# Two alternating PSUM banks for the attention logits, with the output projection moved onto one bank

A Trainium2 kernel in raw Bass, reviewed for correctness before it was run.

## The reference

~~~python
import numpy as np
import jax
import jax.numpy as jnp
def _softmax(x, axis=-1):
    return jax.nn.softmax(x, axis=axis)
def _gelu(x):
    return jax.nn.gelu(x, approximate=True)
def _silu(x):
    return jax.nn.silu(x)
def _sigmoid(x):
    return jax.nn.sigmoid(x)
def _layernorm(x, axis=-1, eps=1e-05):
    m = jnp.mean(x, axis=axis, keepdims=True)
    v = jnp.var(x, axis=axis, keepdims=True)
    return (x - m) / jnp.sqrt(v + eps)
def _scatter_add(tgt, idx, src, axis=0):
    return tgt.at[idx].add(src)
def _segment_sum(src, seg, n):
    return jax.ops.segment_sum(src, seg, n)
kernel_name = 'mk_xattn_ffn_d1_seqx_r8_18c863'
def setup_inputs(seed: int=0):
    np.random.seed(seed)
    _w = jnp.asarray
    def _rec_inputs():
        import jax
        import jax.numpy as jnp
        _rk = jax.random.key(seed)
        x = 7.22e-05 + 1 * jax.random.normal(jax.random.fold_in(_rk, 1), (8, 128, 512), jnp.float32)
        _lenS = 128 - jax.random.randint(jax.random.fold_in(_rk, 7), (8,), 0, max(1, 128 // 4) + 1, jnp.int32)
        _lenS2 = 128 - jax.random.randint(jax.random.fold_in(_rk, 8), (8,), 0, max(1, 128 // 4) + 1, jnp.int32)
        _ctx_4096P = jax.random.normal(jax.random.fold_in(_rk, 11), (8, 16, 512), jnp.float32)
        _ctx_4096c = jax.random.dirichlet(jax.random.fold_in(_rk, 511), 0.3 * jnp.ones((16,), jnp.float32), (8, 128))
        _ctx_4096t = jnp.einsum('bsk,bkd->bsd', _ctx_4096c, _ctx_4096P)
        _ctx_4096t = _ctx_4096t * jax.lax.rsqrt(jnp.mean(jnp.square(_ctx_4096t)) + 1e-12) * 0.953939
        ctx_4096 = 4.13588e-05 + 0.999923 * (_ctx_4096t + 0.3 * jax.random.normal(jax.random.fold_in(_rk, 611), (8, 128, 512), jnp.float32))
        _validS = jnp.arange(128)[None, :] < _lenS[:, None]
        _validS2 = jnp.arange(128)[None, :] < _lenS2[:, None]
        _causal = jnp.tril(jnp.ones((128, 128), dtype=bool))
        mask_1x1xSxS2_bk0 = jnp.logical_not(jnp.broadcast_to(_validS2[0:1, None, None, :], (1, 1, 128, 128)))
        return (x, ctx_4096, mask_1x1xSxS2_bk0)
    x, ctx_4096, mask_1x1xSxS2_bk0 = _rec_inputs()
    def _L0_xattn_setup():
        import jax, jax.numpy as jnp
        import numpy as np
        B, T, D_MODEL = (1, 256, 512)
        NUM_Q_HEADS, NUM_KV_HEADS, KEY_SIZE = (32, 8, 128)
        ATTN_MULT = 0.08838834764831845
        MAX_ATTN_VAL = 30.0
        def rotate_half(x):
            x1, x2 = jnp.split(x, 2, axis=-1)
            return jnp.concatenate((-x2, x1), axis=-1)
        def apply_rope(x):
            b, t, h, d = x.shape
            exponents = jnp.arange(0, d, 2, dtype=jnp.float32)
            inv_freq = 1.0 / 10000.0 ** (exponents / d)
            pos = jnp.arange(t, dtype=jnp.float32)
            phase = pos[:, None] * inv_freq[None, :]
            phase = jnp.tile(phase, (1, 2))[None, :, None, :]
            return (x * jnp.cos(phase) + rotate_half(x) * jnp.sin(phase)).astype(x.dtype)
        key = jax.random.key(seed)
        ks = jax.random.split(key, 8)
        query = jax.random.normal(ks[0], (B, T, D_MODEL), dtype=jnp.float32)
        kk = jax.random.normal(ks[1], (B, T, D_MODEL), dtype=jnp.float32)
        vv = jax.random.normal(ks[2], (B, T, D_MODEL), dtype=jnp.float32)
        mask = jnp.tril(jnp.ones((T, T), dtype=bool))[None, None, :, :]
        s = 0.02
        Wq = jax.random.normal(ks[3], (D_MODEL, NUM_Q_HEADS * KEY_SIZE), dtype=jnp.float32) * s
        Wk = jax.random.normal(ks[4], (D_MODEL, NUM_KV_HEADS * KEY_SIZE), dtype=jnp.float32) * s
        Wv = jax.random.normal(ks[5], (D_MODEL, NUM_KV_HEADS * KEY_SIZE), dtype=jnp.float32) * s
        Wo = jax.random.normal(ks[6], (NUM_Q_HEADS * KEY_SIZE, D_MODEL), dtype=jnp.float32) * s
        return {'query': query, 'key': kk, 'value': vv, 'mask': mask, 'Wq': Wq, 'Wk': Wk, 'Wv': Wv, 'Wo': Wo}
    _L0_xattn_all = _L0_xattn_setup()
    _L0_xattn_in = {k: v for k, v in _L0_xattn_all.items() if k in ('Wq', 'Wk', 'Wv', 'Wo')}
    del _L0_xattn_all
    def _L0_ffn_setup():
        import jax, jax.numpy as jnp
        import numpy as np
        NF4_CODE = jnp.array([-1.0, -0.6961928009986877, -0.5250730514526367, -0.39491748809814453, -0.28444138169288635, -0.18477343022823334, -0.09105003625154495, 0.0, 0.07958029955625534, 0.16093020141124725, 0.24611230194568634, 0.33791524171829224, 0.44070982933044434, 0.5626170039176941, 0.7229568362236023, 1.0], dtype=jnp.float32)
        BLOCKSIZE = 64
        def nf4_quant_dequant(w):
            shape = w.shape
            flat = w.reshape(-1, BLOCKSIZE)
            absmax = jnp.max(jnp.abs(flat), axis=1, keepdims=True)
            normalized = flat / jnp.where(absmax == 0, 1.0, absmax)
            bounds = (NF4_CODE[:-1] + NF4_CODE[1:]) * 0.5
            idx = jnp.searchsorted(bounds, normalized)
            return (NF4_CODE[idx] * absmax).reshape(shape)
        key = jax.random.key(seed)
        k1, k2, k3, kx = jax.random.split(key, 4)
        D, H = (512, 1376)
        scale = 0.02
        w1 = jax.random.normal(k1, (H, D), jnp.float32) * scale
        w2 = jax.random.normal(k2, (H, D), jnp.float32) * scale
        w3 = jax.random.normal(k3, (D, H), jnp.float32) * scale
        x = jax.random.normal(kx, (2, 256, D), jnp.float32)
        return {'x': x, 'w1': w1, 'w2': w2, 'w3': w3}
    _L0_ffn_all = _L0_ffn_setup()
    _L0_ffn_in = {k: v for k, v in _L0_ffn_all.items() if k in ('w1', 'w2', 'w3')}
    del _L0_ffn_all
    return {'x': x, 'ctx_4096': ctx_4096, 'mask_1x1xSxS2_bk0': mask_1x1xSxS2_bk0, 'L0_xattn_Wq': _L0_xattn_in['Wq'], 'L0_xattn_Wk': _L0_xattn_in['Wk'], 'L0_xattn_Wv': _L0_xattn_in['Wv'], 'L0_xattn_Wo': _L0_xattn_in['Wo'], 'L0_ffn_w1': _L0_ffn_in['w1'], 'L0_ffn_w2': _L0_ffn_in['w2'], 'L0_ffn_w3': _L0_ffn_in['w3']}
def reference(x, ctx_4096, mask_1x1xSxS2_bk0, L0_xattn_Wq, L0_xattn_Wk, L0_xattn_Wv, L0_xattn_Wo, L0_ffn_w1, L0_ffn_w2, L0_ffn_w3):
    import jax
    import jax.numpy as jnp
    def _L0_xattn_ref(query, key, value, mask, Wq, Wk, Wv, Wo):
        import jax, jax.numpy as jnp
        import numpy as np
        B, T, D_MODEL = (1, 256, 512)
        NUM_Q_HEADS, NUM_KV_HEADS, KEY_SIZE = (32, 8, 128)
        ATTN_MULT = 0.08838834764831845
        MAX_ATTN_VAL = 30.0
        def rotate_half(x):
            x1, x2 = jnp.split(x, 2, axis=-1)
            return jnp.concatenate((-x2, x1), axis=-1)
        def apply_rope(x):
            b, t, h, d = x.shape
            exponents = jnp.arange(0, d, 2, dtype=jnp.float32)
            inv_freq = 1.0 / 10000.0 ** (exponents / d)
            pos = jnp.arange(t, dtype=jnp.float32)
            phase = pos[:, None] * inv_freq[None, :]
            phase = jnp.tile(phase, (1, 2))[None, :, None, :]
            return (x * jnp.cos(phase) + rotate_half(x) * jnp.sin(phase)).astype(x.dtype)
        b, t, _ = query.shape
        d = KEY_SIZE
        h, kv_h = (NUM_Q_HEADS, NUM_KV_HEADS)
        g = h // kv_h
        q = (query @ Wq).reshape(b, t, h, d)
        k = (key @ Wk).reshape(b, t, kv_h, d)
        v = (value @ Wv).reshape(b, t, kv_h, d)
        q = apply_rope(q)
        k = apply_rope(k)
        q = q.reshape(b, t, kv_h, g, d)
        logits = jnp.einsum('btkgd,bTkd->bkgtT', q, k).astype(jnp.float32)
        logits = logits * ATTN_MULT
        logits = MAX_ATTN_VAL * jnp.tanh(logits / MAX_ATTN_VAL)
        m = mask[:, :, None, :, :]
        logits = jnp.where(m, logits, -1e+30)
        weights = jax.nn.softmax(logits, axis=-1).astype(query.dtype)
        attn = jnp.einsum('bkgtT,bTkd->btkgd', weights, v)
        attn = attn.reshape(b, t, h * d)
        return attn @ Wo
    def _L0_ffn_ref(x, w1, w2, w3):
        import jax, jax.numpy as jnp
        import numpy as np
        NF4_CODE = jnp.array([-1.0, -0.6961928009986877, -0.5250730514526367, -0.39491748809814453, -0.28444138169288635, -0.18477343022823334, -0.09105003625154495, 0.0, 0.07958029955625534, 0.16093020141124725, 0.24611230194568634, 0.33791524171829224, 0.44070982933044434, 0.5626170039176941, 0.7229568362236023, 1.0], dtype=jnp.float32)
        BLOCKSIZE = 64
        def nf4_quant_dequant(w):
            shape = w.shape
            flat = w.reshape(-1, BLOCKSIZE)
            absmax = jnp.max(jnp.abs(flat), axis=1, keepdims=True)
            normalized = flat / jnp.where(absmax == 0, 1.0, absmax)
            bounds = (NF4_CODE[:-1] + NF4_CODE[1:]) * 0.5
            idx = jnp.searchsorted(bounds, normalized)
            return (NF4_CODE[idx] * absmax).reshape(shape)
        dq1 = nf4_quant_dequant(w1)
        dq2 = nf4_quant_dequant(w2)
        dq3 = nf4_quant_dequant(w3)
        gate = jnp.einsum('bsd,hd->bsh', x, dq1)
        up = jnp.einsum('bsd,hd->bsh', x, dq2)
        h = jax.nn.silu(gate) * up
        return jnp.einsum('bsh,dh->bsd', h, dq3)
    x = x + _L0_xattn_ref(_layernorm(x, axis=-1), ctx_4096, ctx_4096, mask_1x1xSxS2_bk0, L0_xattn_Wq, L0_xattn_Wk, L0_xattn_Wv, L0_xattn_Wo)
    x = x + _L0_ffn_ref(_layernorm(x, axis=-1), L0_ffn_w1, L0_ffn_w2, L0_ffn_w3)
    return x
_drawn_inputs = setup_inputs
def setup_inputs(seed=0):
    import zlib
    import numpy as np
    out = dict(_drawn_inputs(seed))
    spreads = {}
    factors = {}
    for name, (base, spread) in spreads.items():
        noise = np.random.default_rng([zlib.crc32(name.encode()), seed]).standard_normal(out[name].shape)
        drawn = base * np.exp(spread * noise) if base else spread * noise
        out[name] = jnp.asarray(drawn.astype(out[name].dtype))
    for name, factor in factors.items():
        out[name] = (out[name] * factor).astype(out[name].dtype)
    return out
~~~

## The kernel before

This version passed the check below.

Parts that the change does not touch are left out, as marked.

~~~python
import numpy as np
import concourse.bass as bass
import concourse.mybir as mybir
B, S, D = 8, 128, 512
TOK = B * S
KT = D // 128
NKV, G, DH = 8, 4, 128
NQ = NKV * G
HID = 1376
HT = -(-HID // 128)
HLAST = HID - 128 * (HT - 1)
BLK = 64
NFW = 11 * D
CH = 22 * BLK
MULT, CAP = 0.08838834764831845, 30.0
EPS = 1e-5
NF4_CODE = [-1.0, -0.6961928009986877, -0.5250730514526367, -0.39491748809814453, -0.28444138169288635,
            -0.18477343022823334, -0.09105003625154495, 0.0, 0.07958029955625534, 0.16093020141124725,
            0.24611230194568634, 0.33791524171829224, 0.44070982933044434, 0.5626170039176941,
            0.7229568362236023, 1.0]
def nf4_constants():
    code = np.array(NF4_CODE, np.float32)
# ... lines 23 to 30 left out
    assert len(steps) == 15
    return [float(b) for b in bounds], steps
def build(nc, x_d, ctx_t, wk_d, wv_d, wq_d, wo_d, nf_first, nf_rest, mask_t, table_d, out_d):
    from contextlib import ExitStack
    f32, f32r, u8 = mybir.dt.float32, mybir.dt.float32r, mybir.dt.uint8
    ALU, ACT, AX = mybir.AluOpType, mybir.ActivationFunctionType, mybir.AxisListType
    BOUNDS, STEPS = nf4_constants()
    ctx = ExitStack()
    with ctx:
        def sem(name):
            return ctx.enter_context(nc.semaphore(name))
        def sb(name, shape, dt=f32, where=ctx):
            return where.enter_context(nc.sbuf_tensor(name, shape, dt))
# ... lines 44 to 74 left out
        with ExitStack() as ffn:
# ... lines 76 to 82 left out
            wgl = sb("wgl", [128, 2, 2, KT, 128], f32r, ffn)
        kcur = sb("kcur", [128, 2, 512])
        vcur = sb("vcur", [128, B, DH + 1])
        sw = sb("sw", [128, 2, 512])
# ... lines 87 to 100 left out
        vst = sb("vst", [128, 4, 512])
        with ExitStack() as context:
            cth = sb("cth", [128, KT, TOK], f32r, context)
            ctl = sb("ctl", [128, KT, TOK], f32r, context)
        with ExitStack() as loop:
            cs_loop = sb("cs_loop", [128, 2, 2, 512], f32, loop)
        sb("ffn_place", [128, 6144])
        woh1 = sb("woh1", [128, G, D], f32r)
        with ExitStack() as start:
            cs_start = sb("cs_start", [128, 2, 2, 512], f32, start)
        wol1 = sb("wol1", [128, G, D], f32r)
        woh, wol = [woh0, woh1], [wol0, wol1]
        ks_d = nc.dram_tensor("ks_scratch", (NKV, 2, 128, 512), f32, kind="Internal").ap()
        vs_d = nc.dram_tensor("vs_scratch", (NKV, 2, 128, B // 2, DH), f32, kind="Internal").ap()
        dq12 = nc.dram_tensor("dq12_scratch", (128, 2 * NFW), f32, kind="Internal").ap()
        dq3 = nc.dram_tensor("dq3_scratch", (128, NFW), f32, kind="Internal").ap()
        bank = [ctx.enter_context(nc.psum_tensor(f"bank{i}", [128, 512], f32)) for i in range(5)]
        avp = ctx.enter_context(nc.psum_tensor("avp", [128, 2, 512], f32))
        trp = ctx.enter_context(nc.psum_tensor("trp", [128, 512], f32))
        prj, prj2, lgp = [bank[0], bank[1]], [bank[2], bank[3]], bank[4]
        trg = [trp, lgp]
        tab_in, mask_in, x_in = sem("tab_in"), sem("mask_in"), sem("x_in")
        piece_in = [sem(f"piece_in{i}") for i in range(4)]
        early_in = [sem(f"early_in{i}") for i in range(8)]
        piece_hi, piece_lo, piece_lo_dve = sem("piece_hi"), sem("piece_lo"), sem("piece_lo_dve")
        k_out = [sem(f"k_out{i}") for i in range(8)]
        v_out = [sem(f"v_out{i}") for i in range(4)]
        k_in = [sem("k_in0"), sem("k_in1")]
        v_in = [sem("v_in0"), sem("v_in1")]
        nf_in, nf_step, nf_above, nf_out = sem("nf_in"), sem("nf_step"), sem("nf_above"), sem("nf_out")
        consts, masks, mask_count = sem("consts"), sem("masks"), sem("mask_count")
        ln_var, ln_guess, ln_step = sem("ln_var"), sem("ln_guess"), sem("ln_step")
        xn_done, xt_done, xt_hi, xt_lo = sem("xn_done"), sem("xt_done"), sem("xt_hi"), sem("xt_lo")
        proj_done, cs_done, roped = sem("proj_done"), sem("cs_done"), sem("roped")
        swapped = [sem("swapped0"), sem("swapped1")]
        vproj_done, v_copied = sem("vproj_done"), sem("v_copied")
        logits_done, tanh_done, exp_done, weights_done = (sem("logits_done"), sem("tanh_done"), sem("exp_done"),
                                                          sem("weights_done"))
        av_done, recip_done, an_done = sem("av_done"), sem("recip_done"), sem("an_done")
        at_done, at_hi, at_lo = sem("at_done"), sem("at_hi"), sem("at_lo")
        out_done, y_done = sem("out_done"), sem("y_done")
        wt_done, wt_hi, wt_lo = sem("wt_done"), sem("wt_hi"), sem("wt_lo")
        gate_done, silu_done, h_done, h_hi, h_lo = (sem("gate_done"), sem("silu_done"), sem("h_done"), sem("h_hi"),
# ... lines 144 to 150 left out
        NSTEP = NKV * B
        NUNIT = NKV * 2 * G
        AHEAD = 6
        def unit_parts(u):
            return u // 8, u % 8 // 4, u % 4
        NK = 16
        WQ0, WO0 = 24, 28
        NF_STEPS = 20
        def products(ru, slot):
            return (cs_start if ru < NK + AHEAD else cs_loop)[:, slot, :, :]
        def split(eng, n):
            if isinstance(n, int) and n <= WO0:
                wait(eng, piece_lo, (n + 1) // 2)
                wait(eng, piece_lo_dve, n // 2)
            else:
                eng.wait_ge(piece_lo, n - WO0 // 2)
        def source(n):
            if 4 <= n < 12:
                return early[:, n - 4, :], early_in[n - 4], 16
            return stage[:, n % 4, :], piece_in[n % 4], 16 * (1 if n < 4 else n // 4 - 1)
        def parts(n):
            k, c = n % 4, n // 4
            if c in (0, 2):
                return cth[:, k, c * 256:c * 256 + 512], ctl[:, k, c * 256:c * 256 + 512]
            if c < 6:
                i = {1: 0, 3: 1, 4: 0, 5: 1}[c]
                return wch[i][:, k, :], wcl[i][:, k, :]
            return wqh[:, k, :, :].rearrange("p k n -> p (k n)"), wql[:, k, :, :].rearrange("p k n -> p (k n)")
        STAGED = 20
        UNITS = [(0, 0), (1, 0), (0, 1), (1, 1)] + [(t, half) for t in range(2, HT) for half in range(2)]
        def units_of(t):
            return UNITS.index((t, 1)) + 1
        def nf_keys(u):
            return range(9 * (u - 5) // 11, 9 * (u - 4) // 11) if u >= 5 else range(0)
        def nf_values(v):
            if v < 4:
                return 0, range(9 + 6 * v // 4, 9 + 6 * (v + 1) // 4)
            return 1, range(15 * (v - 7) // 9, 15 * (v - 6) // 9) if v >= 7 else range(0)
        def first_query(v):
            return {8: 0, 10: 1, 12: 2, 13: 3, 14: 4, 15: 5}.get(v)
        def nf_ffn(n):
            chunk, m = (10, n - 2) if n < 10 else (11, n - 11)
            return chunk, range(15 * m // 8, 15 * (m + 1) // 8) if 0 <= m < 8 else []
        def nf_head(b, last):
            if last:
                return [[], [0, 1], [2, 3, 4], [5, 6, 7], [8], [9], [10, 11], [12, 13, 14]][b]
            return {0: [], 7: [12, 13, 14]}.get(b, [2 * b - 2, 2 * b - 1])
        def wt_bank(n):
            return prj[n % 2] if n < 2 else trg[n % 2]
        def xt_bank(b):
            return prj[b % 2][:, :] if b < 4 else avp[:, b % 2, :]
        @block.sync
        def _(sp):
            def piece(n, src, slot):
                split(sp, n - 3)
                sp.dma_start(stage[:, slot, :], src).then_inc(piece_in[slot], 16)
            def first_piece(n):
                table, back = [(ctx_t, 0), (wk_d, 4), (ctx_t, 4), (wk_d, 8), (wv_d, 16), (wv_d, 16), (wq_d, WQ0)][n // 4]
                if n >= 12:
                    split(sp, n - 3 if n >= 16 else n - 11)
                dst, arrived, _ = source(n)
                sp.dma_start(dst, table[n - back]).then_inc(arrived, 16)
            def nf_load(src, c):
                wait(sp, nf_above, 15 * c)
                sp.dma_start(nfv[:, :], src).then_inc(nf_in, 16)
            def nf_store(dst, c):
                wait(sp, nf_step, NF_STEPS * c + NF_STEPS)
                sp.dma_start(dst, nfa[:, :]).then_inc(nf_out, 16)
            def swap(ru, slot):
                sp.wait_ge(cs_done, ru + 1)
                wait(sp, roped, ru - 1)
                part = products(ru, slot)
                sp.dma_start(sw[0:64, slot, :], part[64:128, 1, :]).then_inc(swapped[slot], 16)
                sp.dma_start(sw[64:128, slot, :], part[0:64, 1, :]).then_inc(swapped[slot], 16)
            def query_swap(u):
                if u < NUNIT:
# ... lines 227 to 244 left out
            for u in range(2, NK):
                swap(u, u % 2)
                k_store(u - 1)
                if u in (9, 12):
                    for n in (20, 21) if u == 9 else (22, 23):
                        first_piece(n)
            k_store(NK - 1)
            for n in range(24, 28):
                first_piece(n)
            for v in range(16):
# ... lines 255 to 260 left out
                if v == 8:
# ... lines 262 to 265 left out
                    wait(sp, consts, 2)
                    sp.dma_start(kcur[:, 0, :], ks_d[0, 0]).then_inc(k_in[0], 16)
                    sp.dma_start(vcur[:, 0:4, 0:DH], vs_d[0, 0]).then_inc(v_in[0], 16)
                c, b = v // B, v % B
# ... lines 270 to 277 left out
            def head_piece(p):
                kv, i = p // 8, p % 8
                if kv < NKV - 1:
                    src = wq_d[(kv + 1) * 4 + i] if i < 4 else wo_d[(kv + 1) * 4 + i - 4]
                    piece(32 + p, src, p % 4)
            def head(kv):
# ... lines 284 to 286 left out
                if kv > 0:
                    wait(sp, av_done, j)
                    sp.dma_start(vcur[:, 4:8, 0:DH], vs_d[kv, 1]).then_inc(v_in[1], 16)
                nf_store(dq3[:, CH:2 * CH] if kv == 0 else dq12[:, (kv - 1) * CH:kv * CH], kv + 1)
                query_swap(j + AHEAD)
                head_piece(j + 4)
                query_swap(j + AHEAD + 1)
                if not last:
                    wait(sp, logits_done, j + 4)
                    sp.dma_start(kcur[:, 0, :], ks_d[kv + 1, 0]).then_inc(k_in[0], 16)
                head_piece(j + 5)
                query_swap(j + AHEAD + 2)
# ... lines 299 to 307 left out
                if not last:
                    wait(sp, logits_done, j + 8)
                    sp.dma_start(kcur[:, 1, :], ks_d[kv + 1, 1]).then_inc(k_in[1], 16)
                head_piece(j + 9)
                query_swap(j + AHEAD + 6)
                head_piece(j + 10)
                query_swap(j + AHEAD + 7)
                if last:
                    wait(sp, nf_out, 16 * 7)
                    for n in range(4):
                        weights_in(n)
                nf_load(nf_first[:, 3 * CH:4 * CH] if last else nf_rest[:, kv * CH:(kv + 1) * CH], kv + 3)
            def weights_in(n):
                if n < 4:
# ... lines 322 to 324 left out
                sp.dma_start(stage[:, n % 4, :], dq12[:, col:col + D]).then_inc(piece_in[n % 4], 16)
            sp.dma_start(kcur[:, 1, :], ks_d[0, 1]).then_inc(k_in[1], 16)
            sp.dma_start(vcur[:, 4:8, 0:DH], vs_d[0, 1]).then_inc(v_in[1], 16)
            for p in range(3):
# ... lines 329 to 343 left out
            for n in range(HT):
                m = 2 * HT + n
                cols = 128 if n < HT - 1 else HLAST
                wait(sp, wt_done, m - 3)
                sp.dma_start(stage[:, m % 4, :].rearrange("p (i h) -> p i h", i=4)[:, :, 0:cols],
# ... lines 349 to 352 left out
            wait(sp, stored, 16 * B)
        @block.tensor
        def _(pe):
            def three(out, pairs):
                n = len(pairs)
                for i, (wh, wl, mh, ml) in enumerate(pairs):
                    nc.tensor.matmul(out, wh, mh, start=i == 0, stop=False)
                    nc.tensor.matmul(out, wh, ml, start=False, stop=False)
                    last = nc.tensor.matmul(out, wl, mh, start=False, stop=i == n - 1)
                return last
            def transpose4(out, src, p=128):
                for i in range(4):
                    last = nc.tensor.transpose(out[0:p, i * 128:(i + 1) * 128], src(i), tab[:, 2, :])
                return last
            def q_unit(u):
                kv, half, g = unit_parts(u)
                if half == 0:
                    split(pe, WQ0 + g + 1 if kv == 0 else 8 * kv + 25 + g)
                wait(pe, cs_done, NK + u - 1)
                o, cs = prj[u % 2][:, :], slice(half * 512, (half + 1) * 512)
                for k in range(KT):
                    nc.tensor.matmul(o, wqh[:, g, k, :], xh[:, k, cs], start=k == 0, stop=False)
                    nc.tensor.matmul(o, wqh[:, g, k, :], xl[:, k, cs], start=False, stop=False)
                    last = nc.tensor.matmul(o, wql[:, g, k, :], xh[:, k, cs], start=False, stop=k == KT - 1)
                last.then_inc(proj_done, 1)
            def out_unit(j):
                kv, b = j // B, j % B
                if b == 0:
                    split(pe, 8 * kv + 32)
                pe.wait_ge(at_lo, j + 1)
                wait(pe, y_done, j - 1)
                o, slot = prj2[j % 2][:, :], j % 4
                wh, wl = woh[kv % 2], wol[kv % 2]
                for g in range(G):
                    ah, al = ath[:, slot, g * 128:(g + 1) * 128], atl[:, slot, g * 128:(g + 1) * 128]
                    nc.tensor.matmul(o, ah, wh[:, g, :], start=g == 0, stop=False)
                    nc.tensor.matmul(o, ah, wl[:, g, :], start=False, stop=False)
                    last = nc.tensor.matmul(o, al, wh[:, g, :], start=False, stop=g == G - 1)
                last.then_inc(out_done, 1)
            for u in range(NK):
                c, half, kvl = u // 8, u % 8 // 4, u % 4
                if u == 0:
                    split(pe, 8)
                if u == 4:
                    split(pe, 12)
                if u == 8:
                    split(pe, 16)
                wait(pe, cs_done, u - 1)
                cs = slice(half * 512, (half + 1) * 512)
                three(prj[u % 2][:, :], [(wch[c][:, k, kvl * 128:(kvl + 1) * 128], wcl[c][:, k, kvl * 128:(kvl + 1) * 128],
                                          cth[:, k, cs], ctl[:, k, cs]) for k in range(KT)]).then_inc(proj_done, 1)
                if u == 0:
                    pe.wait_ge(masks, 1)
                    pe.wait_ge(consts, 1)
                    nc.tensor.matmul(trp[:, 0:S], ones[:, :], maskf[:, :], start=True, stop=True)\
                        .then_inc(mask_count, 1)
                if 6 <= u < 14:
# ... lines 410 to 412 left out
                    if i == 0:
                        pe.wait_ge(masks, 2)
                        pe.wait_ge(tab_in, 16)
                    transpose4(trp, lambda k: nrm[:, i % 2, k * 128:(k + 1) * 128]).then_inc(xt_done, 1)
            for v in range(16):
                c, b = v // B, v % B
                if v % B == 0:
                    split(pe, 20 + 4 * c)
                wait(pe, v_copied, v - 1)
                bs = slice(b * 128, (b + 1) * 128)
                three(prj2[v % 2][:, :], [(cth[:, k, bs], ctl[:, k, bs], wch[c][:, k, :], wcl[c][:, k, :])
                                          for k in range(KT)]).then_inc(vproj_done, 1)
                u = first_query(v)
                if u is not None:
                    pe.wait_ge(xt_lo, 8)
                    q_unit(u)
            def logits(j):
                kv, h, s = j // B, j % B // 4, j % 4
                if s == 0:
                    pe.wait_ge(roped, NK + 8 * kv + 4 * h + 4)
                    pe.wait_ge(k_in[h], 16 * kv + 16)
                wait(pe, weights_done, j)
                nc.tensor.matmul(lgp[:, :], kcur[:, h, s * 128:(s + 1) * 128],
                                 qT[:, h, :, s * 128:(s + 1) * 128], start=True, stop=True).then_inc(logits_done, 1)
            def weighted_values(j):
                kv, b = j // B, j % B
                pe.wait_ge(weights_done, j + 1)
                if b % 4 == 0:
                    pe.wait_ge(v_in[b // 4], 16 * kv + 16)
                wait(pe, an_done, j)
                for g in range(G):
                    av = nc.tensor.matmul(avp[:, g // 2, (g % 2) * (DH + 1):(g % 2 + 1) * (DH + 1)],
                                          eb[:, b % 2, g * 128:(g + 1) * 128], vcur[:, b, :],
                                          start=True, stop=True)
                av.then_inc(av_done, 1)
            def head(kv):
                last = kv == NKV - 1
                for b in range(B):
                    j = 8 * kv + b
                    weighted_values(j)
                    if j + AHEAD < NUNIT:
                        q_unit(j + AHEAD)
                    if j + 2 < NSTEP:
                        logits(j + 2)
                    pe.wait_ge(an_done, j + 1)
# ... lines 458 to 466 left out
            def weight_transposes(n):
# ... lines 468 to 472 left out
                elif n == 3:
                    pe.wait_ge(weights_done, NKV * B)
                else:
                    pe.wait_ge(wt_lo, n - 1)
                transpose4(wt_bank(n), lambda k: stage[:, n % 4, k * 128:(k + 1) * 128]).then_inc(wt_done, 1)
# ... lines 478 to 490 left out
            def hidden(n, w):
                t, half = UNITS[n]
                cs = slice(half * 512, (half + 1) * 512)
                if w == 0:
# ... lines 495 to 497 left out
                    wait(pe, h_done, n - 1)
                return three((prj, prj2)[w][n % 2][:, :],
                             [(wgh[:, t % 2, w, k, :], wgl[:, t % 2, w, k, :], xh[:, k, cs], xl[:, k, cs])
                              for k in range(KT)])
            hidden(0, 0)
            weight_transposes(2)
            weight_transposes(3)
            out_unit(NSTEP - 1)
            token_transposes(4)
            token_transposes(5)
            pe.wait_ge(y_done, NSTEP - 1)
            hidden(0, 1).then_inc(gate_done, 1)
            hidden(1, 0)
            token_transposes(6)
            token_transposes(7)
            pe.wait_ge(y_done, NSTEP)
            hidden(1, 1).then_inc(gate_done, 1)
            weight_transposes(4)
# ... lines 516 to 523 left out
            def w3_transposes(n):
                m = 2 * HT + n
                p = 128 if n < HT - 1 else HLAST
                pe.wait_ge(piece_in[m % 4], 16 * (STAGED + m // 4 + 1))
                wait(pe, wt_lo, m - 1)
                transpose4(trg[m % 2], lambda i: stage[:, m % 4, i * 128:i * 128 + p], p).then_inc(wt_done, 1)
            def down(b, n, o):
                p = 128 if n < HT - 1 else HLAST
                ah, al = hh[0:p, n, b * 128:(b + 1) * 128], hl[0:p, n, b * 128:(b + 1) * 128]
                nc.tensor.matmul(o, ah, w3h[0:p, n, :], start=n == 0, stop=False)
                nc.tensor.matmul(o, ah, w3l[0:p, n, :], start=False, stop=False)
                return nc.tensor.matmul(o, al, w3h[0:p, n, :], start=False, stop=n == HT - 1)
            outs = [prj[0], prj[1], prj2[0], prj2[1]]
            w3_transposes(0)
            w3_transposes(1)
# ... lines 539 to 554 left out
        def _(act):
            def nf_above_bound(c, i):
                wait(act, nf_step, NF_STEPS * c + (4 if i < 2 else 3 + i))
                nc.scalar.activation(nfp[:, i % 2, :], nfv[:, :], ACT.Sign, bias=bnd[:, i:i + 1])\
                    .then_inc(nf_above, 1)
            def high(n):
                slot = n % 4
                act.wait_ge(piece_in[slot], 16 * (n // 4 - 1))
                if n < 36:
                    hi = woh0[:, slot, :] if n < 32 else flat(wqh[:, slot, :, :])
                    act.wait_ge(*((vproj_done, 8) if n < 32 else (proj_done, NK + 5 + slot)))
                else:
                    kv = (n - 32) // 8
                    if n % 8 < 4:
                        hi = flat(wqh[:, slot, :, :])
                        act.wait_ge(proj_done, NK + 8 * kv + 5 + slot)
                    else:
                        hi = woh[(kv + 1) % 2][:, slot, :]
                        act.wait_ge(*((out_done, 8 * kv) if kv > 0 else (vproj_done, 16)))
                nc.scalar.activation(hi, stage[:, slot, :], ACT.Copy).then_inc(piece_hi, 1)
            def flat(ap):
                return ap.rearrange("p k n -> p (k n)")
            for u in range(NK):
                if 6 <= u < 14:
                    i = u - 6
                    act.wait_ge(xt_done, i + 1)
                    nc.scalar.activation(xh[:, :, i * 128:(i + 1) * 128],
                                         trp[:, :].rearrange("p (k t) -> p k t", k=KT), ACT.Copy).then_inc(xt_hi, 1)
                if u == 0:
                    act.wait_ge(consts, 3)
                for i in nf_keys(u):
                    nf_above_bound(0, i)
            for v in range(16):
                act.wait_ge(vproj_done, v + 1)
                wait(act, v_out[v % 4], 16 * (v // 4))
                nc.scalar.activation(vst[:, v % 4, :], prj2[v % 2][:, :], ACT.Copy).then_inc(v_copied, 1)
                chunk, bounds = nf_values(v)
                for i in bounds[0:1]:
                    nf_above_bound(chunk, i)
                for i in bounds[1:]:
                    nf_above_bound(chunk, i)
                if 9 <= v < 13:
                    high(28 + v - 9)
            def weights(j):
                act.wait_ge(logits_done, j + 1)
                nc.scalar.activation(lgp[:, :], lgp[:, :], ACT.Tanh, scale=MULT / CAP).then_inc(tanh_done, 1)
                act.wait_ge(tanh_done, j + 1)
                nc.scalar.activation(lgp[:, :], lgp[:, :], ACT.Exp, scale=CAP).then_inc(exp_done, 1)
            def head(kv):
                last = kv == NKV - 1
                for b in range(B):
                    j = 8 * kv + b
                    bounds = nf_head(b, last)
                    for i in bounds[0:1]:
                        nf_above_bound(kv + 2, i)
                    if not last:
                        high(32 + j)
                    if j + 2 < NSTEP:
                        weights(j + 2)
                    act.wait_ge(at_done, j + 1)
                    wait(act, out_done, j - 3)
                    nc.scalar.activation(ath[:, j % 4, :], trp[:, :], ACT.Copy).then_inc(at_hi, 1)
                    for i in bounds[1:]:
                        nf_above_bound(kv + 2, i)
                    if last and b == 5:
                        weight_hi(0)
                        weight_hi(1)
                        token_hi(0)
                        token_hi(1)
# ... lines 624 to 663 left out
            for n in range(HT):
                m = 2 * HT + n
                p = 128 if n < HT - 1 else HLAST
                act.wait_ge(wt_done, m + 1)
                if n == 0:
# ... lines 669 to 673 left out
        def _(dve):
            def as_f32(ap):
                return ap.bitcast(f32)
            def blocks(ap):
                return ap.rearrange("p (b e) -> p b e", e=BLK)
            def spread(ap):
                return ap.rearrange("p (b o) -> p b o", o=1).to_broadcast([128, CH // BLK, BLK])
            def nf(c, i):
                if i == 0:
# ... lines 683 to 688 left out
                elif i == 1:
                    op = nc.vector.scalar_tensor_tensor(nfg[:, :], nfm[:, :], 0.0, nfm[:, :], ALU.is_equal, ALU.add)
                elif i == 2:
                    op = nc.vector.reciprocal(nfr[:, :], nfg[:, :])
                elif i == 3:
                    op = nc.vector.tensor_tensor(blocks(nfv[:, :]), blocks(nfv[:, :]), spread(nfr[:, :]), ALU.mult)
                else:
                    b = i - 4
                    dve.wait_ge(nf_above, 15 * c + b + 1)
                    if b == 0:
                        if not isinstance(c, int) or c > 0:
                            dve.wait_ge(nf_out, 16 * c)
                        op = nc.vector.tensor_scalar(nfa[:, :], nfp[:, 0, :], STEPS[0], NF4_CODE[0], ALU.mult, ALU.add)
                    else:
                        op = nc.vector.scalar_tensor_tensor(nfa[:, :], nfp[:, b % 2, :], STEPS[b], nfa[:, :],
                                                            ALU.mult, ALU.add)
                op.then_inc(nf_step, 1)
            def rope_parts(ru, slot, both):
                dve.wait_ge(proj_done, ru + 1)
                wait(dve, roped, ru - 1)
                nc.vector.tensor_tensor(
                    products(ru, slot).rearrange("p c (b t) -> p c b t", b=4),
                    prj[slot][:, :].rearrange("p (o b t) -> p o b t", o=1, b=4).to_broadcast([128, 2, 4, S]),
                    both.rearrange("p c (o t) -> p c o t", o=1).to_broadcast([128, 2, 4, S]), ALU.mult)\
                    .then_inc(cs_done, 1)
# ... lines 714 to 739 left out
            dve.wait_ge(mask_step, 2)
            nc.vector.tensor_tensor(maskf[:, :], maskf[:, :], nomask[:, :], ALU.add)
            nc.vector.tensor_tensor(csq[:, 0, :], tab[:, 0, :], keep[:, :], ALU.mult)
            nc.vector.tensor_tensor(csq[:, 1, :], tab[:, 1, :], keep[:, :], ALU.mult).then_inc(masks, 1)
            def ln_moments(k, tokens, ahead=0):
# ... lines 745 to 752 left out
                bs = slice(tokens[0], tokens[-1] + 1)
                nc.vector.tensor_scalar(veps[:, bs], mv[:, bs, 1], EPS, None, ALU.add).then_inc(ln_var, 1)
            def ln_rstd(k, tokens):
                bs = slice(tokens[0], tokens[-1] + 1)
# ... lines 757 to 760 left out
                dve.wait_ge(ln_step, 6 * k + 4)
                nc.vector.tensor_scalar(corr[:, bs], corr[:, bs], -0.5, 1.5, ALU.mult, ALU.add).then_inc(ln_step, 1)
                dve.wait_ge(ln_step, 6 * k + 5)
                nc.vector.tensor_tensor(rstd[:, bs], guess[:, bs], corr[:, bs], ALU.mult).then_inc(ln_step, 1)
# ... lines 765 to 803 left out
                    nf(0, 4 + i)
            for n in range(20, 24):
                first_piece(n)
            for v in range(16):
                if v < 4:
                    first_piece(24 + v)
                if v == 6:
                    for i in range(3):
                        nf(1, i)
                chunk, bounds = nf_values(v)
                for i in bounds[0:1]:
                    nf(chunk, 4 + i)
                u = first_query(v)
                if u is not None:
                    rope_parts(NK + u, u % 2, csq[:, :, :])
                for i in bounds[1:]:
                    nf(chunk, 4 + i)
            def mask(j):
                dve.wait_ge(exp_done, j + 1)
                wait(dve, av_done, j - 1)
                nc.vector.tensor_tensor(eb[:, j % 2, :].rearrange("p (g t) -> p g t", g=G),
                                        lgp[:, :].rearrange("p (g t) -> p g t", g=G),
                                        maskf[:, :].rearrange("p (o t) -> p o t", o=1).to_broadcast([128, G, S]),
                                        ALU.mult).then_inc(weights_done, 1)
            def add_out(unit):
                dve.wait_ge(out_done, unit + 1)
                nc.vector.tensor_tensor(y[:, unit % 8, :], prj2[unit % 2][:, :], y[:, unit % 8, :], ALU.add)\
                    .then_inc(y_done, 1)
            def head(kv):
                last = kv == NKV - 1
                for b in range(B):
                    j = 8 * kv + b
                    if j > 1:
                        add_out(j - 2)
                    dve.wait_ge(av_done, j + 1)
                    nc.vector.reciprocal(rs[:, :].rearrange("p (a c) -> p a c", a=2),
                                         avp[:, :, DH:2 * (DH + 1):DH + 1]).then_inc(recip_done, 1)
                    dve.wait_ge(recip_done, j + 1)
                    nc.vector.tensor_tensor(
                        nrm[:, b % 2, :].rearrange("p (a c d) -> p a c d", a=2, c=2),
                        avp[:, :, 0:2 * (DH + 1)].rearrange("p a (c d) -> p a c d", c=2)[:, :, :, 0:DH],
                        rs[:, :].rearrange("p (a c o) -> p a c o", a=2, c=2).to_broadcast([128, 2, 2, DH]),
                        ALU.mult).then_inc(an_done, 1)
                    bounds = nf_head(b, last)
                    before = max(1, len(bounds) - 1)
                    for i in bounds[:before]:
                        nf(kv + 2, 4 + i)
                    if b == 0:
# ... lines 852 to 859 left out
                    nc.vector.tensor_tensor(atl[:, j % 4, :], trp[:, :], as_f32(ath[:, j % 4, :]),
                                            ALU.subtract).then_inc(at_lo, 1)
                    if j + 2 < NSTEP:
                        mask(j + 2)
                    if last and b == 4:
                        dve.wait_ge(y_done, NSTEP - 5)
                        dve.wait_ge(roped, NK + NUNIT)
                        ln_stats(1, range(0, 2))
                        normalise(0, sw)
                        normalise(1, sw)
                    if last and b == 5:
                        weight_lo(0)
                        weight_lo(1)
                        dve.wait_ge(y_done, NSTEP - 4)
                        ln_moments(2, range(2, 4))
                        for i in range(2):
# ... lines 876 to 889 left out
            for kv in range(NKV):
                head(kv)
            add_out(NSTEP - 2)
            dve.wait_ge(y_done, NSTEP - 1)
            ln_stats(3, range(4, 6))
            normalise(4, sw)
            normalise(5, sw)
            weight_lo(2)
            weight_lo(3)
            add_out(NSTEP - 1)
            dve.wait_ge(y_done, NSTEP)
            ln_stats(4, range(6, B))
            for b in range(4, 6):
                token_lo(b, 1, xt_bank(b))
                normalise(b + 2, sw)
            def hidden(n):
                t, half = UNITS[n]
                dve.wait_ge(silu_done, n + 1)
                wait(dve, h_lo, n - 1)
                nc.vector.tensor_tensor(hf[:, n % 2, :], prj2[n % 2][:, :], sg[:, n % 2, :], ALU.mult)\
                    .then_inc(h_done, 1)
                dve.wait_ge(h_done, n + 1)
# ... lines 912 to 930 left out
            for n in range(HT):
                m = 2 * HT + n
                p = 128 if n < HT - 1 else HLAST
                dve.wait_ge(wt_hi, m + 1)
                nc.vector.tensor_tensor(w3l[0:p, n, :].rearrange("h (a r q) -> h a q r", a=2, q=2),
                                        trg[m % 2][0:p, :].rearrange("h (a q r) -> h a q r", a=2, q=2),
                                        as_f32(w3h[0:p, n, :]).rearrange("h (a r q) -> h a q r", a=2, q=2),
                                        ALU.subtract).then_inc(wt_lo, 1)
            outs = [prj[0], prj[1], prj2[0], prj2[1]]
            for b in range(B):
                dve.wait_ge(down_done, b + 1)
                nc.vector.tensor_tensor(y[:, b, :], outs[b % 4][:, :], y[:, b, :], ALU.add).then_inc(final_done, 1)
        @block.gpsimd
        def _(pool):
            def low(slot, hi, lo, n):
                pool.wait_ge(piece_hi, n + 1)
                nc.gpsimd.tensor_tensor(lo, stage[:, slot, :], hi.bitcast(f32), ALU.subtract).then_inc(piece_lo, 1)
            def flat(ap):
                return ap.rearrange("p k n -> p (k n)")
            def rope(ru, slot, dst):
                pool.wait_ge(cs_done, ru + 1)
                pool.wait_ge(swapped[slot], 32 * (ru // 2 + 1))
                nc.gpsimd.tensor_tensor(dst, products(ru, slot)[:, 0, :], sw[:, slot, :], ALU.add).then_inc(roped, 1)
            def first_low(n):
                pool.wait_ge(piece_hi, n + 1)
# ... lines 956 to 983 left out
            def query_rope(u):
                kv, half, g = unit_parts(u)
                if u < 8:
                    pool.wait_ge(k_out[u], 32)
                else:
                    pool.wait_ge(logits_done, 8 * (kv - 1) + 4 * half + 4)
                rope(NK + u, u % 2, qT[:, half, g, :])
# ... lines 991 to 1026 left out
def kernel(x, ctx_4096, mask_1x1xSxS2_bk0, L0_xattn_Wq, L0_xattn_Wk, L0_xattn_Wv, L0_xattn_Wo,
# ... lines 1028 to 1046 left out
    phase = np.tile(np.arange(S, dtype=np.float32)[None, :] * inv[:, None], (2, 1)).astype(np.float32)
# ... lines 1048 to 1052 left out
    args = [nc.dram_tensor(name, a.shape, mybir.dt.from_np(a.dtype), kind="ExternalInput").ap()
            for name, a in arrays.items()]
    out = nc.dram_tensor("out", (B, S, D), mybir.dt.float32, kind="ExternalOutput").ap()
# ... lines 1056 to 1059 left out
~~~

## The change

Logits, tanh, exp and mask all used the single bank `lgp`, so `logits(j)` could not start before `mask(j - 1)` had finished. The change alternates the logits between `lgp` and `prj2[1]`, which lets the TensorEngine run one step further ahead of the softmax. The output projection gives up its second bank and stays on `prj2[0]`. Its last unit goes to `prj2[1]`, so the feed-forward phase still finds both banks free at the points where it waits for them.

~~~diff
--- before.py
+++ after.py
@@ -118,8 +118,9 @@
         avp = ctx.enter_context(nc.psum_tensor("avp", [128, 2, 512], f32))
         trp = ctx.enter_context(nc.psum_tensor("trp", [128, 512], f32))
         prj, prj2, lgp = [bank[0], bank[1]], [bank[2], bank[3]], bank[4]
         trg = [trp, lgp]
+        lgs = [lgp, prj2[1]]
         tab_in, mask_in, x_in = sem("tab_in"), sem("mask_in"), sem("x_in")
         piece_in = [sem(f"piece_in{i}") for i in range(4)]
         early_in = [sem(f"early_in{i}") for i in range(8)]
         piece_hi, piece_lo, piece_lo_dve = sem("piece_hi"), sem("piece_lo"), sem("piece_lo_dve")
@@ -194,8 +195,10 @@
         def nf_head(b, last):
             if last:
                 return [[], [0, 1], [2, 3, 4], [5, 6, 7], [8], [9], [10, 11], [12, 13, 14]][b]
             return {0: [], 7: [12, 13, 14]}.get(b, [2 * b - 2, 2 * b - 1])
+        def out_bank(j):
+            return prj2[1] if j == NSTEP - 1 else prj2[0]
         def wt_bank(n):
             return prj[n % 2] if n < 2 else trg[n % 2]
         def xt_bank(b):
             return prj[b % 2][:, :] if b < 4 else avp[:, b % 2, :]
@@ -379,10 +382,12 @@
                 kv, b = j // B, j % B
                 if b == 0:
                     split(pe, 8 * kv + 32)
                 pe.wait_ge(at_lo, j + 1)
-                wait(pe, y_done, j - 1)
-                o, slot = prj2[j % 2][:, :], j % 4
+                wait(pe, y_done, j)
+                if j == NSTEP - 1:
+                    pe.wait_ge(weights_done, NSTEP)
+                o, slot = out_bank(j)[:, :], j % 4
                 wh, wl = woh[kv % 2], wol[kv % 2]
                 for g in range(G):
                     ah, al = ath[:, slot, g * 128:(g + 1) * 128], atl[:, slot, g * 128:(g + 1) * 128]
                     nc.tensor.matmul(o, ah, wh[:, g, :], start=g == 0, stop=False)
@@ -430,10 +435,10 @@
                 kv, h, s = j // B, j % B // 4, j % 4
                 if s == 0:
                     pe.wait_ge(roped, NK + 8 * kv + 4 * h + 4)
                     pe.wait_ge(k_in[h], 16 * kv + 16)
-                wait(pe, weights_done, j)
-                nc.tensor.matmul(lgp[:, :], kcur[:, h, s * 128:(s + 1) * 128],
+                wait(pe, weights_done, j - 1)
+                nc.tensor.matmul(lgs[j % 2][:, :], kcur[:, h, s * 128:(s + 1) * 128],
                                  qT[:, h, :, s * 128:(s + 1) * 128], start=True, stop=True).then_inc(logits_done, 1)
             def weighted_values(j):
                 kv, b = j // B, j % B
                 pe.wait_ge(weights_done, j + 1)
@@ -596,11 +601,11 @@
                 if 9 <= v < 13:
                     high(28 + v - 9)
             def weights(j):
                 act.wait_ge(logits_done, j + 1)
-                nc.scalar.activation(lgp[:, :], lgp[:, :], ACT.Tanh, scale=MULT / CAP).then_inc(tanh_done, 1)
+                nc.scalar.activation(lgs[j % 2][:, :], lgs[j % 2][:, :], ACT.Tanh, scale=MULT / CAP).then_inc(tanh_done, 1)
                 act.wait_ge(tanh_done, j + 1)
-                nc.scalar.activation(lgp[:, :], lgp[:, :], ACT.Exp, scale=CAP).then_inc(exp_done, 1)
+                nc.scalar.activation(lgs[j % 2][:, :], lgs[j % 2][:, :], ACT.Exp, scale=CAP).then_inc(exp_done, 1)
             def head(kv):
                 last = kv == NKV - 1
                 for b in range(B):
                     j = 8 * kv + b
@@ -821,14 +826,14 @@
             def mask(j):
                 dve.wait_ge(exp_done, j + 1)
                 wait(dve, av_done, j - 1)
                 nc.vector.tensor_tensor(eb[:, j % 2, :].rearrange("p (g t) -> p g t", g=G),
-                                        lgp[:, :].rearrange("p (g t) -> p g t", g=G),
+                                        lgs[j % 2][:, :].rearrange("p (g t) -> p g t", g=G),
                                         maskf[:, :].rearrange("p (o t) -> p o t", o=1).to_broadcast([128, G, S]),
                                         ALU.mult).then_inc(weights_done, 1)
             def add_out(unit):
                 dve.wait_ge(out_done, unit + 1)
-                nc.vector.tensor_tensor(y[:, unit % 8, :], prj2[unit % 2][:, :], y[:, unit % 8, :], ALU.add)\
+                nc.vector.tensor_tensor(y[:, unit % 8, :], out_bank(unit)[:, :], y[:, unit % 8, :], ALU.add)\
                     .then_inc(y_done, 1)
             def head(kv):
                 last = kv == NKV - 1
                 for b in range(B):
~~~

## The check

The check is the build for the chip, then a run in the instruction-level simulator with its race detector on. The run must end, and the outputs must be finite and agree with the reference within bounds. The ways it can end:

A. it passes
B. a data race: two accesses to the same memory (SBUF, PSUM or DRAM) that nothing orders, a PSUM bank conflict among them
C. a semaphore race: a wait that different increments can meet, or an increment or clear that is not ordered with a wait and can change what the wait sees
D. deadlock or hang: instructions wait on each other for ever, whether the build finds the cycle, the simulator stops, or the run times out
E. NaN or inf turns up in an output or on the way
F. wrong values: finite, but they differ from the reference by more than the check allows
G. a read of memory that was never written or still holds another tile's data, or an access out of bounds
H. the build refuses the kernel: no space, an operand or instruction that the hardware rules do not allow, or a check of the builder such as low-precision accumulation
I. the chip stops the program with an error

## The review, before the run

The risk is bank ownership. `prj2[1]` (bank 3) now serves the V projection, then the odd logits, then the last output unit, then the FFN `hidden` units. Each handover needs an ordering edge.

**Steady state of the logits banks.** `logits(j)` writes `lgs[j % 2]`. The previous users of that bank are tanh, exp and `mask` of step j-2. `wait(pe, weights_done, j - 1)` means `mask(j-2)` has finished, and that mask waited for `exp_done` j-1. Tanh, exp and mask all index `lgs[j % 2]` consistently. Safe for j >= 2.

**Output projection on one bank.** `out_unit(j)` writes `prj2[0]` after `wait(pe, y_done, j)`, so `add_out(j-1)` has read it. `add_out` uses the same `out_bank(unit)`. `out_unit(0)` follows the V copy of v=14 through `at_lo`, `at_hi` and the in-order ScalarEngine. Safe.

**Deadlock.** `out_unit(j)` needs j add-outs. `add_out(j-1)` is at the top of DVE step j+1 and needs only `out_unit(j-1)`. `logits(j+2)` needs `weights_done` j+1, which `weighted_values(j)` has already awaited. At the tail, `out_unit(63)` needs `y_done` 63. That comes from `add_out(NSTEP - 2)` right after the heads, and nothing before it waits on unit 63. No cycle.

**Tail banks.** The last odd logits (j=63) sit in bank 3. `out_unit(63)` adds `pe.wait_ge(weights_done, NSTEP)`. `hidden(0, 1)` takes `prj2[0]` after `y_done` 63, and `hidden(1, 1)` takes `prj2[1]` after `y_done` 64. Both still match. `weight_transposes(3)` on `lgp` waits for `weights_done` 64. Safe.

**Accumulation flags.** The Trainium skill's PSUM page says a first matmul clears the written bits of its whole bank. Logits and output groups sit in different banks until `out_unit(63)`, and each logits group is one matmul with start and stop. Safe.

**Counts and other buffers.** `eb[:, j % 2, :]` keeps its `av_done` wait. `kcur` and `qT` are still released by `logits_done`, whose order is unchanged. Each counter that the change touches keeps its single producer. Shapes and dtypes are the same, since both banks are [128, 512] f32.

**First odd step, the least trusted place.** `logits(1)` writes bank 3.
- The last earlier user is V unit v=15. The TensorEngine writes `prj2[v % 2]` = `prj2[1]`, and the ScalarEngine reads it in `activation(vst[:, v % 4, :], prj2[v % 2][:, :], ACT.Copy).then_inc(v_copied, 1)`. That copy brings `v_copied` to 16.
- The projection loop waits only `wait(pe, v_copied, v - 1)`, so the TensorEngine has seen at most 14 from it.
- For j=1 the new wait is `weights_done` >= 0, which is no wait. s=1, so the `roped` and `k_in` waits are skipped too.
- `logits(0)` waited for `roped` 20 and `k_in[0]` 16. `q_unit(5)` waited for `cs_done` 20.
- `cs_done` 20 is `rope_parts(NK + 3)` at DVE v=13. It follows the bound-10 step of NF4 chunk 1, which needs ScalarEngine work after the v=13 copy. That proves `v_copied` 14 and no more.
- The first `kcur` load is issued at SP v=8, and the swap for query 3 should fall near v=13 or 14.

Before the change, `logits(1)` went to `lgp` after `weights_done` 1. The old `out_unit(1)` reached bank 3 behind `at_lo` 2. Both lie behind the ScalarEngine's last V copy. The new version drops that implied edge and adds no `v_copied` 16 wait.

In time, the copy probably finishes while `q_unit(5)` streams its twelve matmuls, so values may come out right. A detector that works from ordering still sees a TensorEngine write and a ScalarEngine read of bank 3 with nothing between them. The omitted start-up lines could hold such a wait, but the old code had no need of one.

Chances: A 0.23, B 0.67, C 0.02, D 0.03, E 0.01, F 0.02, G 0.01, H 0.005, I 0.005.

Forecast: B.

## The result

The version failed with a data race.

~~~text
PsumBankConflict: PSUM bank conflict (core 0): Activation READ(bank3) and the earlier PE WRITE(bank3) both use PSUM bank 3, partitions 0-31, and nothing orders them: the earlier instruction is PE instruction #491 and engine Activation is only synchronized with PE instructions through #477. Two engines may not access one 2048-byte PSUM bank within the same 32-partition quadrant at the same time, reads included and whether or not their bytes overlap (here partitions 0-127 on PE and 0-127 on Activation): the bank is one single-ported RAM per partition and the hardware does not arbitrate. On trn2 the NEFF runs to completion and NRT reports TRAINIUM_NC_ERROR_TYPE_PSUM_COLLISION (NRT_EXEC_COMPLETED_WITH_ERR, code 1004), a colliding read can return corrupted data and a colliding Activation or DVE write is mostly dropped; measured for every pairing of a PE write, an Activation read or write and a DVE read or write in one block, clean across quadrants and across banks. Order the two with a semaphore wait, or put them on different banks. (neuron-cc's scheduler fences such pairs, in a pass concourse does not run; Tile serializes the accesses to each PSUM bank.)
Prior Instruction I-1401 :  PE Matmult out=[dt.float32@bank3_set:[[512, 128], [1, 512]]] in=[dt.float32@qT_set+128:[[4096, 128], [512, 4], [1, 128]], dt.float32@kcur_set+128:[[1024, 128], [1, 128]]] start_tensor_calc=True stop_tensor_calc=True tile_size=(128, 128) tile_position=(0, 0)  update:S[logits_done]++1
Current Instruction I-5253 : ACT Activation wait:S[v_out3]>=48 out=[dt.float32@vst_set+1536:[[2048, 128], [1, 512]]] in=[dt.float32@bank3_set:[[512, 128], [1, 512]], 0, 1, 0] func=ActivationFunctionType.Copy  update:S[v_copied]++1
~~~

## The repair

A later version passed the same check. Against the failing version:

~~~diff
--- before.py
+++ after.py
@@ -431,18 +431,20 @@
                 if u is not None:
                     pe.wait_ge(xt_lo, 8)
                     q_unit(u)
             def logits(j):
                 kv, h, s = j // B, j % B // 4, j % 4
                 if s == 0:
                     pe.wait_ge(roped, NK + 8 * kv + 4 * h + 4)
                     pe.wait_ge(k_in[h], 16 * kv + 16)
                 wait(pe, weights_done, j - 1)
+                if j == 1:
+                    pe.wait_ge(v_copied, 16)
                 nc.tensor.matmul(lgs[j % 2][:, :], kcur[:, h, s * 128:(s + 1) * 128],
                                  qT[:, h, :, s * 128:(s + 1) * 128], start=True, stop=True).then_inc(logits_done, 1)
             def weighted_values(j):
                 kv, b = j // B, j % B
                 pe.wait_ge(weights_done, j + 1)
                 if b % 4 == 0:
                     pe.wait_ge(v_in[b // 4], 16 * kv + 16)
                 wait(pe, an_done, j)
                 for g in range(G):
~~~

## Why

**The fault.** The added line `lgs = [lgp, prj2[1]]`, used by `nc.tensor.matmul(lgs[j % 2][:, :], ...)`, sends the odd logits to bank 3. That bank is also `prj2[1]`, where the V projection puts its odd units. Nothing holds the first odd logits back until the last V unit has been copied out.

**The two instructions.** The Activation instruction writes `vst_set+1536`, which is slot 3 of `vst`, and waits for `v_out3` >= 48. In `wait(act, v_out[v % 4], 16 * (v // 4))` that gives v % 4 = 3 and v // 4 = 3, so v = 15. The PE instruction reads `kcur_set+128` and `qT_set+128`, which is h = 0, s = 1.

The instruction numbers fix its step. V unit 15 ends with the matmul whose `vproj_done` the copy awaits, so Activation is synchronized through that one, #477. `first_query(15)` is 5, so `q_unit(5)` follows with KT × 3 = 12 matmuls, #478 to #489. Then `logits(0)` is #490 and `logits(1)` is #491, the number reported. This takes only matmuls as counted, and the calls of `logits(0)` and `logits(1)` are among the lines left out, but the sum fits exactly.

**Why no wait covers it.** For j = 1, `wait(pe, weights_done, j - 1)` asks for 0. With s = 1 the `roped` and `k_in` waits are skipped. The V loop's `wait(pe, v_copied, v - 1)` reaches only 14, while the copy of unit 15 makes 16. `cs_done` 20, awaited in `q_unit(5)`, lies behind NF4 bound 10. The ScalarEngine computes that bound after copy 13, which again proves only 14.

The previous version was safe. `logits(1)` used `lgp`, and bank 3 was next written by `out_unit(1)`, behind `at_lo` 2. That depends on `at_hi`, which the ScalarEngine raises in program order after its last V copy. Moving the logits to bank 3 removed this implied order.

**The repair.** The two lines `if j == 1:` and `pe.wait_ge(v_copied, 16)` add the missing edge. `v_copied` reaches 16 only when copy 15 has completed, so the read is over before `logits(1)` is issued. One wait is enough, because every later use of bank 3 by the TensorEngine comes after it in program order, and for j >= 2 the `weights_done` wait covers the previous logits in the same bank. This is a real ordering of the two accesses and does more than silence the check.

The wait closes no cycle. Copy 15 depends on `vproj_done`, `v_out[3]` and the ScalarEngine's earlier work, which waits for NF4 steps and for the weight pieces that `high` reads. None of these that is shown needs `logits(1)`, and the repaired version passed.

**Lines with no part in the fault.** `out_bank`, the tighter `wait(pe, y_done, j)`, the `weights_done` wait before the last output unit, and the indexing in `weights` and `mask` stay unchanged in the repair.

**Not settled.** The message calls the matmul the earlier access and the copy the current one, but prints no times. If the matmul did run first, the V values of unit 15 (batch 7, KV heads 4 to 7) were overwritten before they were copied. The check stopped at the conflict, so no output was compared.

## On a chip

Yes, it can do harm. The Trainium skill's PSUM page reports that a TensorE write and a ScalarE read overlapping in one bank and quadrant raise `PSUM_COLLISION` and that the reader mostly gets wrong data. By the code, a matmul that lands wholly before the copy would also replace the V values; how the two fall in time on a chip is not run.

## The review in hindsight

The forecast and the cause were right. The step that decided it was to look at the first odd step separately from the steady state: "For j=1 the new wait is `weights_done` >= 0, which is no wait." The review then bounded the proven `v_copied` count at 14 through the projection loop and `cs_done`; for the `k_in` and `roped` paths it only placed the load at SP v=8 and estimated where the swap falls in SP's loop, whose lines are partly left out. It also named the pair that the tool reported and the missing wait that the repair adds.

One remark was weaker: "In time, the copy probably finishes while `q_unit(5)` streams its twelve matmuls, so values may come out right." No duration was worked out. Between copies 14 and 15 the ScalarEngine also runs NF4 bounds 11 and 12, since `nf_values(14)` gives range(11, 13), each with its own `nf_step` wait. Copy 15 then also waits for `v_out[3]` at 48. The message lists the matmul as the earlier access, which does not favour that estimate. The forecast did not depend on it.

## What to carry to other kernels

When a change moves a buffer onto a PSUM bank that an earlier phase used, find the last reader of that bank in the earlier phase and the first writer in the new one, and look for the wait that joins them. A wait written for the steady state can ask for zero on the first trip of each slot, so work out its value for the first use of every bank. An old order that held only through a longer chain can vanish when a stage moves; here one wait on the old phase's copy counter at the first odd step restored it.
